# Top-p attention with graph walks, then a multi-head graph attention layer

A Trainium2 kernel in Tile, and a series of changes to it. Each change is traced through the code, then its result is given.

Layer 0 runs twice over 22 row tiles: TensorE forms attention logits in PSUM, ScalarE exponentiates them with row sums, a top-p search picks what counts, and `weigh` multiplies the transposed weights by the values. Adjacency walks, written as Python generators, run between the attention steps: `slot` advances the lists `going` and `doing`, the mixing of adjacency blocks, and the walk stream. Intermediate terms go to DRAM tiles `c1`, `c2` and `c3` and are loaded back by `beside`: the first walk adds the terms of `c1` in `after_walk0` and `last_rows`, and `finish` adds up those of `c2` and `c3`. Layer 1 then does masked multi-head attention in spans of up to eight tiles, and a flag computed on the chip selects a general version of layer 0 if the fast one does not hold. Tile derives the semaphores from the reads and writes of each tile, and the slots of each tag order the reuse of buffers.

## The inputs

The reference program's inputs, by name, type and shape:

~~~text
x: float32 [2708, 256]
adj: float32 [2708, 2708]
L0_gnn_W1: float32 [64, 256]
L0_gnn_W2: float32 [64, 64]
L0_gnn_W3: float32 [64, 256]
L0_gnn_U1: float32 [2, 256, 256]
L0_gnn_U2: float32 [2, 256, 256]
L0_gnn_ln_g: float32 [256]
L0_gnn_ln_b: float32 [256]
L1_gnn_W: float32 [4, 256, 64]
L1_gnn_a: float32 [4, 128, 1]
~~~

## The kernel

This version passes the check below. Parts that the changes do not touch are left out, as marked.

~~~python
from contextlib import ExitStack
import concourse.bass as bass
import concourse.tile as tile
from concourse import mybir
from concourse.masks import make_identity
from concourse._compat import with_exitstack
F32 = mybir.dt.float32
BF16 = mybir.dt.bfloat16
I32 = mybir.dt.int32
AF = mybir.ActivationFunctionType
ALU = mybir.AluOpType
AX = mybir.AxisListType
PSUM = bass.MemoryType.PSUM
P = 128
TOP_P = 0.9
LN_EPS = 1e-5
NEG_SLOPE = 0.2
CHUNK = 512
CHUNKS_0, SORTED_0 = 16, 56
CHUNKS_1, SORTED_1 = 28, 48
SEGS = 7
GUESS = (-15.51493, 1.904322, -0.01908268)
STEP = (0.8376, 6.606, 0.9177, 3.68, 3.28)
JUMP = (0.665, 13.0, 0.2)
NARROW = 26.0
SPEND_BETWEEN, SPEND_1 = 14, (12, 11, 11, 12, 11, 11)
HELD, WAITING = 6, 4
SIDE = 32
LN2 = 0.6931471805599453
Z_LOW, Z_HIGH = 1e-25, 1e30
# ... lines 31 to 47 left out
):
    nc = tc.nc
    N, D = x.shape
    DA = w1T.shape[1]
    STEPS = u1T.shape[0]
    H, _, FO = gat_w.shape
    DC = D // P
    NT = (N + P - 1) // P
# ... lines 56 to 59 left out
    HT = NT // 2
# ... lines 61 to 67 left out
    const = ctx.enter_context(tc.tile_pool(name="const", bufs=1))
    small = ctx.enter_context(tc.tile_pool(name="small", bufs=4))
# ... lines 70 to 80 left out
    HALF, PAIRS = D // 2, NT // 2
    xe = const.tile([P, NT, D + 2], F32, name="xe")
    for one in (HALF, D + 1):
        nc.gpsimd.memset(xe[:, :, one : one + 1], 1.0)
    wx = const.tile([P, DC, D + 2 * H], F32, name="wx")
    ident = const.tile([P, P], F32, name="ident")
    make_identity(nc, ident)
    minus_half = const.tile([P, 1], F32, name="minus_half")
    nc.gpsimd.memset(minus_half, -0.5)
    sb, tj, s_src = (const.tile([P, NT, H], F32, name=k) for k in ("sb", "tj", "s_src"))
    kept = ctx.enter_context(tc.tile_pool(name="kept", bufs=1, space=bass.MemoryType.DRAM))
    vd = [kept.tile([P, D], F32, name=f"v_{t}") for t in range(NT)]
    xd = kept.tile([P, NT, D], F32, name="xd")
    bad = const.tile([1, 1], I32, name="bad")
    g_sb = const.tile([P, D], F32, name="g_sb")
    b_sb = const.tile([P, D], F32, name="b_sb")
    LATE = 3
    x_late = const.tile([P, LATE, D], F32, name="x_late")
    engines = {nc.tensor.engine, nc.scalar.engine, nc.vector.engine, nc.gpsimd.engine}
    def load_x(dst):
        step = 4
        for t0 in range(0, NT, step):
            by_tile(dst[:, t0:, 0:D], x, t0, min(t0 + step, NT))
    def layernorm(dst, src, m):
        st = small.tile([P, 6], F32, name="ln_st")
        nc.vector.bn_stats(st[:m], src)
        mv = small.tile([P, 2], F32, name="ln_mv")
        nc.vector.bn_aggr(mv[:m], st[:m])
        ve = small.tile([P, 1], F32, name="ln_ve")
        nc.vector.tensor_scalar(ve[:m], mv[:m, 1:2], LN_EPS, None, op0=ALU.add)
        rs = small.tile([P, 1], F32, name="ln_rs")
# ... lines 112 to 116 left out
    def layernorm_beside(dst, src, m):
        col = {k: small.tile([P, 1], F32, name=f"lb_{k}")[:m] for k in ("nm", "sq", "rs", "nb")}
# ... lines 119 to 128 left out
    def sources(t, pool, room, queue=nc.sync, src=None):
        m = rows[t]
        src = xe[:m, t, 0:D] if src is None else src
        tp = room()
        for c in range(DC):
            nc.tensor.transpose(tp[:, c, :m], src[:, c * P : (c + 1) * P], ident[:m, :m])
        xT = pool.tile([P, DC, P], F32, name="xT")
        nc.scalar.copy(xT[:, :, :m], tp[:, 0:DC, :m])
        yield
        wp = room().rearrange("p a b -> p (a b)")
        for c in range(DC):
            nc.tensor.matmul(
                wp[:m, : D + 2 * H], xT[:, c, :m], wx[:, c, :],
                start=(c == 0), stop=(c == DC - 1),
            )
        nc.scalar.activation(sb[:m, t, :], wp[:m, D : D + H], AF.Exp)
        nc.scalar.activation(tj[:m, t, :], wp[:m, D : D + H], AF.Exp, scale=NEG_SLOPE - 1.0)
        nc.scalar.copy(s_src[:m, t, :], wp[:m, D + H : D + 2 * H])
        vt = pool.tile([P, D], F32, name="cs")
        for h in range(H):
            cols = slice(h * FO, (h + 1) * FO)
            nc.scalar.activation(
                vt[:m, cols], wp[:m, cols], AF.Copy, scale=sb[:m, t, h : h + 1]
            )
        queue.dma_start(vd[t][:m], vt[:m])
    def norms(t, hh, xt):
        m = rows[t]
        yield from layernorm(hh, hh, m)
        nc.gpsimd.tensor_mul(hh, hh, g_sb[:m])
        nc.gpsimd.tensor_add(hh, hh, xt[:m])
        yield
        yield from layernorm(hh, hh, m)
        yield
        yield
    GT = 8
    spans = [list(range(g, min(g + GT, NT))) for g in range(0, NT, GT)]
    GW = GT * rows[0]
    assert all(rows[t] == rows[span[0]] for span in spans for t in span)
    shared = [
        kept.tile([len(span) * H, rows[span[0]]], F32, name=f"shared{g}")
        for g, span in enumerate(spans)
    ]
    line = const.tile([GT * H, P], F32, name="line")
    def share(g, tr):
        span, m = spans[g], rows[spans[g][0]]
        k = len(span) * H
        nc.tensor.transpose(
            tr[:k, 0, :m],
            s_src[:m, span[0] : span[-1] + 1, :].rearrange("p t h -> p (t h)"), ident[:m, :m],
        )
        nc.scalar.activation(line[:k, :m], tr[:k, 0, :m], AF.Exp, scale=1.0 - NEG_SLOPE)
        nc.sync.dma_start(shared[g], line[:k, :m])
    def spread(g, r):
        lines = shared[g].rearrange("(t h) m -> h t m", h=H)
        n = len(spans[g]) * rows[spans[g][0]]
        for k in range(2):
            for h in range(2):
                nc.sync.dma_start(
                    r[k][:, h, :n].rearrange("p (t m) -> p t m", t=len(spans[g])),
                    lines[2 * k + h].partition_broadcast(P),
                )
    first = list(range(GT, NT - LATE)) + list(range(GT)) + list(range(NT - LATE, NT))
    def neighbours(g, j, adjp):
        parts = bars(g, j, adjp)
        next(parts)
        return next(parts)
    def bars(g, j, adjp):
        k = rows[j]
        i0, i1 = off[spans[g][0]], off[spans[g][-1] + 1]
        bar = adjp.tile([P, NT - HT, P], F32, name="blk")
        bar = bar.rearrange("p t d -> p (t d)")[:k, : i1 - i0]
        nc.sync.dma_start(bar, adjT[off[j] : off[j + 1], i0:i1])
        yield
        nc.scalar.activation(bar, bar, AF.Sign)
# ... lines 203 to 207 left out
    def room(pool):
        return [
            pool.tile([P, N], F32, name="e")[:, : 2 * GW].rearrange("p (h i) -> p h i", h=2)
            for _ in range(2)
        ]
    def turned(e, m, n, pool, ps, copy):
        grp = groups[n]
        tr = ps.tile([P, 4, P], F32, name="tr")
        for q, t in enumerate(grp):
            nc.tensor.transpose(
                tr[: rows[t], q, :m], e[:m, off[t] : off[t + 1]], ident[:m, :m]
            )
        eT = pool.tile([P, 4, P], F32, name="eT")
        k = rows[grp[0]]
        copy(eT[:k, : len(grp), :m], tr[:k, : len(grp), :m])
        return eT
    def weigh(acc, ahead, m, value, turn_next, between=None):
        for n, grp in enumerate(groups):
            eT, ahead = ahead, turn_next(n + 1)
            for q, t in enumerate(grp):
                nc.tensor.matmul(
                    acc, eT[: rows[t], q, :m], value(t),
                    start=(t == 0), stop=(t == NT - 1),
                )
            if between:
                between(n)
        return ahead
    def general_layer0():
        with ExitStack() as l0:
            rowp = l0.enter_context(tc.tile_pool(name="rowp", bufs=2))
            w0 = l0.enter_context(tc.tile_pool(name="w0", bufs=1))
            w1_sb = w0.tile([P, DC, DA], F32, name="w1_sb")
            w3_sb = w0.tile([P, DC, DA], F32, name="w3_sb")
            w2_sb = w0.tile([P, DA], F32, name="w2_sb")
            u_sb = w0.tile([P, STEPS, 2, DC, D], F32, name="u_sb")
# ... lines 243 to 251 left out
            NB = 24
            halves = w0.tile([P, NB], F32, name="halves")
            for k in range(NB):
                nc.gpsimd.memset(halves[:, k : k + 1], 2.0 ** (-k))
            keep = l0.enter_context(tc.tile_pool(name="keep", bufs=1))
            ep = l0.enter_context(tc.tile_pool(name="ep", bufs=2))
            wk = l0.enter_context(tc.tile_pool(name="wk", bufs=1))
            tpp = l0.enter_context(tc.tile_pool(name="tpp", bufs=4))
            adjp = l0.enter_context(tc.tile_pool(name="adjp", bufs=2))
            ps_lg = l0.enter_context(tc.tile_pool(name="ps_lg", bufs=2, space=PSUM))
            ps_tr = l0.enter_context(tc.tile_pool(name="ps_tr", bufs=2, space=PSUM))
            ps_ac = l0.enter_context(tc.tile_pool(name="ps_ac", bufs=2, space=PSUM))
            ps_sm = l0.enter_context(tc.tile_pool(name="ps_sm", bufs=2, space=PSUM))
            qT = keep.tile([P, N], F32, name="qT")
            kT = keep.tile([P, N], F32, name="kT")
            xf1 = keep.tile([P, NT, D], F32, name="xf1")
            xa1 = keep.tile([P, NT, D], F32, name="xa1")
            rinv = keep.tile([P, NT], F32, name="rinv")
            def project(s, t, src):
                m = rows[t]
                lo, hi = s * DA, (s + 1) * DA
                tp = ps_sm.tile([P, DC, P], F32, name="sm")
                for c in range(DC):
                    nc.tensor.transpose(tp[:, c, :m], src[:m, c * P : (c + 1) * P], ident[:m, :m])
                xT = rowp.tile([P, DC, P], F32, name="xT")
                nc.scalar.copy(xT[:, :, :m], tp[:, :, :m])
                pj = ps_sm.tile([P, 3, P], F32, name="sm")
# ... lines 279 to 284 left out
                h1 = rowp.tile([P, P], F32, name="h1")
# ... lines 286 to 291 left out
            def scores(s, t):
                m = rows[t]
                lo, hi = s * DA, (s + 1) * DA
                e = ep.tile([P, N], F32, name="e")
                for c0, w in chunks:
                    lg = ps_lg.tile([P, CHUNK], F32, name="lg")
# ... lines 298 to 302 left out
                nmx = small.tile([P, 1], F32, name="nmx")
                nc.vector.tensor_reduce(nmx[:m], e[:m], axis=AX.X, op=ALU.max, negate=True)
                z = small.tile([P, 1], F32, name="z")
                nc.scalar.activation(e[:m], e[:m], AF.Exp, bias=nmx[:m], accum_out=z[:m])
                tau = small.tile([P, 1], F32, name="tau")
                nc.vector.tensor_scalar(tau[:m], z[:m], TOP_P, None, op0=ALU.mult)
                return e, tau
            def top_p(t, e, tau):
                m = rows[t]
                cand = small.tile([P, 1], F32, name="cand")
                mass = small.tile([P, 1], F32, name="mass")
                hit = small.tile([P, 1], F32, name="hit")
                nc.vector.memset(cand, 2.0 ** (-15 + 8))
                def evaluate():
                    scr = wk.tile([P, N], F32, name="scr")
                    nc.vector.scalar_tensor_tensor(
                        scr[:m], e[:m], cand[:m], e[:m],
                        op0=ALU.is_ge, op1=ALU.mult, accum_out=mass[:m],
                    )
# ... lines 322 to 332 left out
                bits = small.tile([P, NB], F32, name="bits")
# ... lines 334 to 351 left out
                same = wk.tile([P, N], BF16, name="same")
                n_same = small.tile([P, 1], F32, name="n_same")
# ... lines 354 to 357 left out
                ntheta = small.tile([P, 1], F32, name="ntheta")
                nc.vector.tensor_scalar(ntheta[:m], theta[:m], -1.0, None, op0=ALU.mult)
                rth = small.tile([P, 1], F32, name="rth")
                nc.vector.reciprocal(rth[:m], theta[:m])
                above = small.tile([P, 1], F32, name="above")
# ... lines 363 to 365 left out
                need = small.tile([P, 1], F32, name="need")
# ... lines 367 to 369 left out
                count = wk.tile([P, N], F32, name="scr")
# ... lines 371 to 380 left out
                rden = small.tile([P, 1], F32, name="rden")
                nc.vector.reciprocal(rden[:m], mass[:m])
                return rden
            def attend(t, e, rden, cur, dst):
                m = rows[t]
                ac = ps_ac.tile([P, CHUNK], F32, name="ac")
                def turn_next(n):
                    return turned(e, m, n, tpp, ps_tr, nc.scalar.copy) if n < len(groups) else None
                weigh(ac[:m, :D], turn_next(0), m, lambda j: cur[: rows[j], j, 0:D], turn_next)
                nc.scalar.activation(dst, ac[:m, :D], AF.Copy, scale=rden[:m])
            def walk(s, t, dst):
                m = rows[t]
                blk = adjp.tile([P, NT, P], F32, name="blk")
                by_tile(blk[:, :, :m], adjT[:, off[t] : off[t + 1]])
                cur, w = (xe, D + 1) if s == 0 else (xf1, D)
                ac = ps_ac.tile([P, CHUNK], F32, name="ac")
# ... lines 397 to 402 left out
                if s == 0:
                    rsum = small.tile([P, 1], F32, name="rsum")
                    nc.vector.tensor_scalar(rsum[:m], ac[:m, D : D + 1], 1.0, None, op0=ALU.add)
                    nc.vector.reciprocal(r, rsum[:m])
                own = rowp.tile([P, D], F32, name="own")
                nc.vector.tensor_add(own[:m], ac[:m, :D], cur[:m, t, 0:D])
                nc.vector.tensor_scalar(dst, own[:m], r, None, op0=ALU.mult)
            def finish(t, xf2, xa2):
                m = rows[t]
                terms = (xf1[:m, t, :], xa1[:m, t, :], xf2[:m], xa2[:m])
                yT = rowp.tile([P, STEPS * 2 * DC, P], F32, name="yT")
                for n in range(STEPS):
                    tp = ps_sm.tile([P, 2 * DC, P], F32, name="sm")
                    for k in range(2):
                        for c in range(DC):
                            nc.tensor.transpose(
                                tp[:, k * DC + c, :m],
                                terms[2 * n + k][:, c * P : (c + 1) * P], ident[:m, :m],
                            )
                    nc.scalar.copy(yT[:, 2 * DC * n : 2 * DC * (n + 1), :m], tp[:, :, :m])
                zp = ps_ac.tile([P, CHUNK], F32, name="ac")
                us = u_sb.rearrange("p s k c e -> p (s k c) e")
                for n in range(STEPS * 2 * DC):
                    nc.tensor.matmul(
                        zp[:m, :D], yT[:, n, :m], us[:, n, :],
                        start=(n == 0), stop=(n == STEPS * 2 * DC - 1),
                    )
                xt = xe[:m, t, 0:D]
                hh = rowp.tile([P, D], F32, name="hh")
                nc.vector.tensor_add(hh[:m], zp[:m, :D], xt)
                list(layernorm(hh[:m], hh[:m], m))
                nc.vector.tensor_mul(hh[:m], hh[:m], g_sb[:m])
                nc.vector.tensor_add(hh[:m], hh[:m], b_sb[:m])
                nc.vector.tensor_add(hh[:m], hh[:m], xt)
                list(layernorm(xt, hh[:m], m))
            for t in range(NT):
                project(0, t, xe[:, t, 0:D])
            for s in range(STEPS):
                cur = xe if s == 0 else xa1
                ahead = scores(s, 0)
                for t in range(NT):
# ... lines 444 to 449 left out
                    else:
                        xf = rowp.tile([P, D], F32, name="xf2")
                        xa = rowp.tile([P, D], F32, name="xa2")
# ... lines 453 to 459 left out
            for t in range(NT):
                for _ in sources(t, rowp, lambda: ps_tr.tile([P, 4, P], F32, name="tr")):
                    pass
    def fast_layer0(ep, adjp):
        l0 = ExitStack()
        heldp, finp, rowp, tpp, w0, keep, sortp, keepb, wk = (
            l0.enter_context(tc.tile_pool(name=name, bufs=bufs))
# ... lines 467 to 471 left out
        BW = PAIRS * P
        ps_lg, ps_wk, ps_at, ps_tr = (
            l0.enter_context(tc.tile_pool(name=name, bufs=bufs, space=PSUM))
            for name, bufs in (("ps_lg", 2), ("ps_wk", 1), ("ps_at", 1), ("ps_tr", 1))
        )
        HN = N // 2
# ... lines 478 to 481 left out
        u_sb = w0.tile([P, 2, DC, STEPS, D], F32, name="u_sb")
        wkqk = w0.tile([P, DC, 3, DA], F32, name="wkqk")
        tmp = heldp.tile([P, D], F32, name="xa1")
        w1_raw = tmp[:, 0:P].rearrange("p (c e) -> p c e", c=DC)
        w2_sb = tmp[:DA, P : P + DA]
        w1_sb = heldp.tile([P, D], F32, name="xa1")[:DA].rearrange("p (c d) -> p c d", c=DC)
# ... lines 488 to 491 left out
        xm = keep.tile([P, NT, D], F32, name="xm")
# ... lines 493 to 498 left out
        def constant(name, value, width=1, pool=w0):
            c = pool.tile([P, width], F32, name=name)
            nc.gpsimd.memset(c, value)
            return c
# ... lines 503 to 507 left out
        place = w0.tile([P, 8], F32, name="place")
        for k in range(8):
            nc.gpsimd.memset(place[:, k : k + 1], float(k))
        facts = [
            [
                constant(f"fact{s}{k}", v, NT, const)
                for k, v in enumerate((1.0, 1.0, 0.0, float(sorted_[s]), 0.0))
            ]
            for s in range(STEPS)
        ]
        wants = const.tile([P, NT, SEGS], F32, name="wants")
        haves = const.tile([P, NT, SEGS], F32, name="haves")
        nc.gpsimd.memset(wants, 0.0)
        nc.gpsimd.memset(haves, 0.0)
        ba = keepb.tile([P, NT, D], F32, name="ba")
        qT = keep.tile([P, N], F32, name="qT")
        dram = l0.enter_context(tc.tile_pool(name="dram", bufs=1, space=bass.MemoryType.DRAM))
        c1 = [dram.tile([P, D], F32, name=f"c1_{t}") for t in range(NT)]
        c2 = [dram.tile([P, D], F32, name=f"c2_{t}") for t in range(NT)]
        c3 = {t: dram.tile([P, D], F32, name=f"c3_{t}") for t in range(NT - WAITING)}
        kT = [wk.tile([P, HN], F32, name="junk"), keep.tile([P, HN], F32, name="kT1")]
        rinv = keep.tile([P, NT], F32, name="rinv")
        BLOCKS = ("D11", "S2", "S3", "S1", "D22", "S4")
        mixed = {
            (key, i): dram.tile([P, PAIRS * rows[2 * i]], F32, name=f"{key}_{i}")
            for key in BLOCKS for i in range(PAIRS)
        }
        xmd = dram.tile([P, NT, D], F32, name="xmd")
        spare_u = u_sb[:, 0].rearrange("p c s d -> p (c s d)")
        p1, y1, y2 = (spare_u[:, k * HALF : (k + 1) * HALF] for k in range(3))
        u_rows = u_sb[:, 1].rearrange("p c s d -> p (c s) d")
        lines = [u_rows[:, k, :] for k in range(4)]
        lines += [spare_u[:, c : c + D] for c in (3 * HALF, 3 * HALF + D)]
        walking = []
        turns_taken = [0]
        def free_bank():
            if walking:
                return ps_lg.tile([P, 2, CHUNK], F32, name="lg")[:, 0].rearrange(
                    "p (a b) -> p a b", a=4
                )
            turns_taken[0] ^= 1
            return ps_wk.tile([P, CHUNK], F32, name=f"walk{turns_taken[0]}").rearrange(
                "p (a b) -> p a b", a=4
            )
        J_PARTS = ((0, 8, P), (8, PAIRS, 110))
        def compact(flat, m):
            return flat[:, : PAIRS * m].rearrange("p (j d) -> p j d", d=m)
        def new_block(m):
            blk = adjp.tile([P, NT - HT, P], F32, name="blk")
            return compact(blk.rearrange("p t d -> p (t d)"), m)
        def fetch(dst, t, odd):
            cols = adjT[:, off[t] : off[t + 1]]
            for j0, j1, k in J_PARTS:
                src = cols[off[2 * j0] : off[2 * j1]].rearrange(
                    "(j two p) d -> two p j d", two=2, p=k
                )
                nc.sync.dma_start(dst[:k, j0:j1, :], src[odd])
        def put(key, i, src):
            to = compact(mixed[key, i], rows[2 * i])
            for j0, j1, k in J_PARTS:
                nc.sync.dma_start(to[:k, j0:j1, :], src[:k, j0:j1, :])
        def get(key, i, dst):
            at = compact(mixed[key, i], rows[2 * i])
            for j0, j1, k in J_PARTS:
                nc.sync.dma_start(dst[:k, j0:j1, :], at[:k, j0:j1, :])
        def mixes():
            pieces_ = ((0, 4, P), (4, 8, P), (8, PAIRS, 110))
            def load(i):
                m = rows[2 * i]
                b11, b21, b22 = (new_block(m) for _ in range(3))
                both = wk.tile([P, 2 * BW], F32, name="scr")
                b12, n = compact(both[:, :BW], m), compact(both[:, BW:], m)
                if i == 0:
                    for b in (b11, b21, b22, b12):
                        nc.gpsimd.memset(b[:, :, 0:1], 0.0)
                for b, t, odd in (
                    (b11, 2 * i, 0), (b21, 2 * i + 1, 0), (b22, 2 * i + 1, 1), (b12, 2 * i, 1)
                ):
                    fetch(b, t, odd)
                return b11, b12, b21, b22, n
            for i in range(PAIRS):
                m = rows[2 * i]
                b11, b12, b21, b22, n = load(i)
                yield
                yield
                yield
                for key, b in (("D11", b11), ("D22", b22)):
                    nc.gpsimd.tensor_add(b[:m, i, :], b[:m, i, :], ident[:m, :m])
                    put(key, i, b)
                count = 0
                for key, dst, x0, x1, op in (
                    ("S3", n, b11, b21, ALU.subtract),
                    ("S1", b21, b21, b22, ALU.add),
                    ("S2", b11, b21, b11, ALU.subtract),
                    ("S4", b12, b12, b11, ALU.subtract),
                ):
                    for j0, j1, k in pieces_:
                        at = (slice(0, k), slice(j0, j1), slice(None))
                        nc.gpsimd.tensor_tensor(dst[at], x0[at], x1[at], op=op)
                        count += 1
                        if count % 2 == 0:
                            if j1 == PAIRS:
                                put(key, i, dst)
                            yield
                    if count % 2:
                        put(key, i, dst)
        def query_weights():
# ... lines 615 to 618 left out
            for c in range(DC):
# ... lines 620 to 623 left out
                nc.vector.tensor_copy(wkqk[:, c, 1], tr[:, 0, :DA])
        def project(s, c0, w, pj, xT, copy_q, copy_k):
            for lo, hi, h in ((c0, min(c0 + w, HN), 0), (max(c0, HN), c0 + w, 1)):
                if lo >= hi:
# ... lines 628 to 630 left out
                for c in range(DC):
# ... lines 632 to 634 left out
                    )
                copy_k(kT[s][here, lo - h * HN : hi - h * HN], pj[here, at])
                copy_q(qT[there, lo:hi], pj[there, at])
                nc.sync.dma_start(qT[here, lo:hi], qT[there, lo:hi])
        def turn(src, m, tp, copy, xT=None):
            if xT is None:
                xT = rowp.tile([P, DC, P], F32, name="xT")
            for c in range(DC):
                nc.tensor.transpose(
                    tp[:, c, :m], src[:m, c * P : (c + 1) * P], ident[:m, :m]
                )
            copy(xT[:, :, :m], tp[:, 0:DC, :m])
            return xT
        def scores(s, t):
            m = rows[t]
            cols = slice(off[t], off[t + 1])
            e = ep.tile([P, N], F32, name="e")
            halves = e.rearrange("p (h n) -> p h n", h=2)
            zp = small.tile([P, 3], F32, name="zp")
            for n, (c0, w) in enumerate(pieces):
                lg = ps_lg.tile([P, 2, CHUNK], F32, name="lg")
                for h in range(2):
                    part = slice(h * DA, (h + 1) * DA)
                    nc.tensor.matmul(
                        lg[:m, h, :w], qT[part, cols], kT[s][part, c0 : c0 + w],
                        start=True, stop=True,
                    )
                nc.scalar.activation(
                    halves[:m, :, c0 : c0 + w], lg[:m, :, :w], AF.Exp,
                    accum_out=zp[:m, n : n + 1],
                )
                if n == 1:
                    yield
            z = facts[s][0][:m, t : t + 1]
            nc.gpsimd.tensor_add(z, zp[:m, 0:1], zp[:m, 1:2])
            nc.gpsimd.tensor_add(z, z, zp[:m, 2:3])
            tau = new("tau", m)
            nc.gpsimd.tensor_scalar(tau, z, TOP_P, None, op0=ALU.mult)
            return e, z, tau
        def new(name, m):
            return small.tile([P, 1], F32, name=name)[:m]
        def tally(t, e, rth, func, name):
            m = rows[t]
            acc = new(name, m)
            junk = wk.tile([P, HN], F32, name="junk").bitcast(BF16)
            nc.scalar.activation(
                junk[:m], e[:m], func, scale=rth, bias=minus1[:m], accum_out=acc
            )
            return acc
# ... lines 684 to 715 left out
        def bound(t, e, z, tau, rth, sign, over):
# ... lines 717 to 733 left out
            scr = wk.tile([P, N], F32, name="scr")
# ... lines 735 to 740 left out
        def candidates(s, t, src):
            m = rows[t]
            size = -(-N // parts[s])
            cand = sortp.tile([P, CHUNKS_1, 8], F32, name="cand")[:m, : parts[s]]
            for n in range(parts[s]):
                if n == parts[s] // 2:
                    yield
                nc.vector.max(cand[:, n, :], src[:m, n * size : min(N, (n + 1) * size)])
            return cand
        def settle(s, t, e, cand, tau):
# ... lines 751 to 755 left out
            work = sortp.tile([P, CHUNKS_1 * 8], F32, name="work")[:m, : parts[s] * 8]
            top = sortp.tile([P, SORTED_0], F32, name="top")[:m, :want]
# ... lines 758 to 761 left out
            sums = sortp.tile([P, SORTED_0], F32, name="sums")[:m, :want]
# ... lines 763 to 773 left out
            if s:
                yield
                need = new("need", m)
                upto = small.tile([P, SEGS], F32, name="upto")[:m]
# ... lines 778 to 791 left out
                few = sortp.tile([P, SEGS, 8], F32, name="few")[:m]
                none = sortp.tile([P, SEGS, 8], F32, name="none")[:m]
# ... lines 794 to 802 left out
                key = wk.tile([P, N], F32, name="scr")
# ... lines 804 to 813 left out
        def search(s, t):
            e, z, tau = yield from scores(s, t)
            if s:
                seen = yield from survey(t, e, z, tau)
                src, rest = bound(t, e, z, tau, *seen)
            else:
                src, rest = e, tau
            yield
            cand = yield from candidates(s, t, src)
            yield
            ready[t] = e, (yield from settle(s, t, e, cand, rest))
        def halves_of(t, m):
            return xe[:m, t, :].rearrange("p (h c) -> p h c", h=2)[:, :, 0:HALF]
# ... lines 827 to 833 left out
        fourth = flat[:, 3 * PAIRS * HALF :]
        def operand(odd, cols, j0, j1):
            return xe[:, 2 * j0 : 2 * j1, :].rearrange("p (j two) c -> p j two c", two=2)[
                :, :, odd, cols
            ]
# ... lines 839 to 850 left out
        MOVING = {
# ... lines 852 to 859 left out
        PRODUCTS = {
# ... lines 861 to 863 left out
        THREE, TWO, FIRST = (1, 6, 5, 2, 7, 3, 4), (1, 6, 2, 7, 5, 4, 3), (1, 2, 6, 5, 7, 3, 4)
        BETWEEN = 3
        def order_of(s, i):
            return THREE if s == 0 and i < BETWEEN else FIRST if (s, i) == (1, 0) else TWO
        def walks():
# ... lines 869 to 881 left out
            def beside(s, t):
                m = rows[t]
                if s and t >= NT - LATE:
                    ca = x_late[:, t - NT + LATE, :]
                    nc.gpsimd.memset(ca[:, 0:1], 0.0)
                else:
                    ca = finp.tile([P, D], F32, name="ca", bufs=4)
                if not s:
                    nc.sync.dma_start(ca[:m], c1[t][:m])
                    return ca, None
                cb = finp.tile([P, D], F32, name="cb")
                nc.sync.dma_start(ca[:m], x[off[t] : off[t + 1], :])
                nc.sync.dma_start(cb[:m], c2[t][:m])
                if t in c3:
                    assert t in stored
                    held[t] = finp.tile([P, D], F32, name="cc")
                    nc.sync.dma_start(held[t][:m], c3[t][:m])
                return ca, cb
            AHEAD = 3
            blocks = [load(at) for at in range(AHEAD)]
            walking.append(True)
            yield
            last_bank = 1
            for at, (s, i, n) in enumerate(queue):
                a, b = 2 * i, 2 * i + 1
                m = rows[a]
                _, name, chain = PRODUCTS[n]
                while s and (
                    owing & {(t, 0) for t in (NT - 2, NT - 1)} or (at % 7 > 1 and blending)
                ):
                    yield True
                blk = blocks.pop(0)
                if at + AHEAD < len(queue):
                    blocks.append(load(at + AHEAD))
                if at % 7 == 0:
                    use, over = {}, set()
                    xa, xb = (rowp.tile([P, D + 1], F32, name="xw", bufs=4) for _ in range(2))
                    if order_of(s, i) is THREE:
                        home = dict(zip("XYZW", ((7 * i + k) % 3 for k in (0, 1, 2, 6))))
                    else:
                        k = 1 if last_bank == 0 else 0
                        home = dict(X=k, Y=1 - k, Z=k, W=1 - k)
                if at % 7 == (3 if s else 0):
                    aside = {t: beside(s, t) for t in (a, b)}
                start = chain not in use
                if start:
                    pool, label = (ps_wk, f"walk{home[chain]}") if home[chain] < 2 else (ps_at, "att")
                    use[chain] = pool.tile([P, CHUNK], F32, name=label)
                w = HALF + 1 if s == 0 and n in (1, 2, 5) else HALF
                ac = use[chain][:m, :w]
                last_bank = home[chain]
                for j in range(PAIRS):
                    k = rows[2 * j]
                    nc.tensor.matmul(
                        ac, blk[:k, j, :], MOVING[name](j, k, w),
                        start=start and j == 0, stop=j == PAIRS - 1, skip_group_check=True,
                    )
                    if j == PAIRS - 1:
# ... lines 940 to 995 left out
        def reblend():
# ... lines 997 to 1002 left out
            for name in ("T1", "T4"):
                for part in J_PARTS:
                    blend(name, *part)
            blending.clear()
        def early_bar(j):
            parts = bars(0, j, adjp)
            next(parts)
            yield
            yield
            yield
            early.append(next(parts))
        def after_walk0(t, xw, ca, _):
            m = rows[t]
            yield
            nc.gpsimd.tensor_scalar(xw, xw, rinv[:m, t : t + 1], None, op0=ALU.mult)
            nc.gpsimd.tensor_add(xw, xw, ca[:m])
            yield
            nc.sync.dma_start(xmd[:m, t], xw)
            rows_kept.append(t)
        def last_rows(t, xw, ca, h):
            m, cols = rows[t], slice(h * HALF, (h + 1) * HALF)
            yield
            nc.gpsimd.tensor_scalar(
                xw[:, cols], xw[:, cols], rinv[:m, t : t + 1], None, op0=ALU.mult
            )
            nc.gpsimd.tensor_add(halves_of(t, m)[:, h, :], xw[:, cols], ca[:m, cols])
            owing.remove((t, h))
        pair = []
        def after_attention0(t, xa):
            m = rows[t]
            yield
            if t % 2 == 0:
                pair[:] = [rowp.tile([P, DC, 2 * P], F32, name="xT2", bufs=1)]
# ... lines 1036 to 1045 left out
        def terms1(t, xT):
            m = rows[t]
            cy = free_bank().rearrange("p a b -> p (a b)")
            for c in range(DC):
                nc.tensor.matmul(
                    cy[:m], xT[:, c, :], u_sb[:, 0, c].rearrange("p s e -> p (s e)"),
                    start=(c == 0), stop=(c == DC - 1),
                )
            cs = rowp.tile([P, D], F32, name="cs")
            nc.scalar.copy(cs[:m], cy[:m, 0:D])
            nc.scalar.copy(
                halves_of(t, m), cy[:m, D : 2 * D].rearrange("p (h c) -> p h c", h=2)
            )
            nc.sync.dma_start(c1[t][:m], cs[:m])
        def terms2(t, xT):
            m = rows[t]
            cy = free_bank().rearrange("p a b -> p (a b)")
            for c in range(DC):
                nc.tensor.matmul(
                    cy[:m], xT[:, c, :m], u_sb[:, 1, c].rearrange("p s e -> p (s e)"),
                    start=(c == 0), stop=(c == DC - 1),
                )
            cs = rowp.tile([P, D], F32, name="cs")
            nc.scalar.copy(cs[:m], cy[:m, 0:D])
            nc.scalar.copy(ba[:m, t, :], cy[:m, D : 2 * D])
            nc.sync.dma_start(c2[t][:m], cs[:m])
        def finish(t, xw, ca, cb):
            m = rows[t]
            yield
            nc.scalar.activation(xw, xw, AF.Copy, scale=rinv[:m, t : t + 1])
            while t not in held or (t >= NT - LATE and not walked):
                yield
            late = t >= NT - LATE
            xt = xe[:m, t, 0:D] if late else lines[t % len(lines)][:m]
            nc.gpsimd.tensor_add(xt, ca[:m], cb[:m])
            nc.gpsimd.tensor_add(xt, xt, xw)
            nc.gpsimd.tensor_add(xt, xt, held.pop(t)[:m])
            nc.gpsimd.tensor_add(ca[:m], ca[:m], b_sb[:m])
            if not late:
                yield
                yield from norms(t, xt, ca)
                yield from sources(t, rowp, free_bank, src=xt)
                nc.sync.dma_start(xd[:m, t], xt)
        going, doing, stored, owing = [], [], set(), set()
        early, walked, blending, begun, rows_kept = [], [], [], [], []
        ready, held = {}, {}
        stream, mixing = walks(), mixes()
        owed = [0]
        def advance(parts):
            for g in list(parts):
                if next(g, parts) is parts:
                    parts.remove(g)
        def slot(spend, begin=None):
            advance(going)
            if begin and begin[1] < NT:
                going.append(search(*begin))
                next(going[-1])
            advance(doing)
            if begun:
                next(mixing, None)
            owed[0] += spend
            while owed[0] > 0:
                owed[0] -= 1
                if next(stream, True):
                    break
        def step(s, cur, spend):
            turned_first = None
            for t in range(NT):
                m = rows[t]
                e, rden = ready[t]
                ac = ps_at.tile([P, CHUNK], F32, name="att")
                if s == 0 and t == NT - 1:
                    list(mixing)
                if s and t == NT - 2:
                    share(0, free_bank())
                if s and t == NT - 1:
                    ahead.extend(room(ep))
                    spread(0, ahead)
                def between(n):
                    last = n == len(groups) - 1
                    if last:
                        xa = heldp.tile([P, D], F32, name="xa1")
                        nc.scalar.activation(xa[:m], ac[:m, :D], AF.Copy, scale=rden)
                        if s and t in c3:
                            nc.scalar.dma_start(c3[t][:m], xa[:m])
                            stored.add(t)
                        elif s:
                            held[t] = xa
                        else:
                            doing.append(after_attention0(t, xa))
                    if (s, t) == (0, NT - 1):
                        for name, at in (("T3", 1), ("T2", 2), ("T1", 2), ("T4", 4)):
                            if n == at:
                                for part in J_PARTS:
                                    blend(name, *part)
                        if last:
                            next(stream)
                    slot(spend[n], (s, t + 3) if n == len(groups) - 2 else None)
                def turn_next(n):
                    u = t + n // len(groups)
                    if u == NT:
                        return None
                    return turned(ready[u][0], rows[u], n % len(groups), tpp, ps_tr, nc.scalar.copy)
# ... lines 1149 to 1153 left out
        def layer1_weights():
            tmp = wk.tile([P, N], F32, name="scr")
# ... lines 1156 to 1177 left out
        def turn_x(grp):
            k = rows[grp[0]]
            w, c0 = k * len(grp), off[grp[0]]
            tp = ps_lg.tile([P, 2, CHUNK], F32, name="lg")
# ... lines 1182 to 1221 left out
        def verdict(room):
            good = small.tile([P, 2, NT], F32, name="good")
            for s, r in enumerate(sorted_):
                z, nxt, most, above, left = facts[s]
                ok, more = good[:, s, :], small.tile([P, NT], F32, name="more")
# ... lines 1227 to 1261 left out
            total = small.tile([P, 1], F32, name="total")
# ... lines 1263 to 1274 left out
    def layer1(ep, adjp, r=None, verdict=None, early=()):
        l1 = ExitStack()
        DEEP = 3
        pp, rp, *pj, keep, keep_first = (
            l1.enter_context(tc.tile_pool(name=name, bufs=bufs))
# ... lines 1280 to 1284 left out
        ps_u = l1.enter_context(tc.tile_pool(name="ps_u", bufs=2, space=PSUM))
        ps_v = [
            [
                l1.enter_context(tc.tile_pool(name=f"ps_v{k}{c}", bufs=1, space=PSUM))
# ... lines 1289 to 1292 left out
        def bank(k, c):
            return ps_v[k][c].tile([P, CHUNK], F32, name=f"acc{k}_{c}")
        v = {}
        for t in reversed(first):
            v[t] = (keep_first if t in first[:4] else keep).tile([P, H, FO], F32, name=f"v{t}")
        def aux():
            return ps_u.tile([P, H, P], F32, name="aux")
        def settle(g, t, val, den, u, last):
# ... lines 1301 to 1305 left out
            rden = small.tile([P, H], F32, name="rden")
# ... lines 1307 to 1309 left out
            res = pp.tile([P, H, FO], F32, name="res", bufs=5)
# ... lines 1311 to 1327 left out
            o = pp.tile([P, D], F32, name="o")[:m]
            if last:
                st = small.tile([P, 6], F32, name="ln_st")[:m]
                mv = small.tile([P, 2], F32, name="ln_mv")[:m]
                ve, rs, nb = (small.tile([P, 1], F32, name=f"ln_{k}")[:m] for k in ("ve", "rs", "nb"))
# ... lines 1333 to 1359 left out
        def mask(n):
            if n < len(order):
                g, _, j = order[n]
                if g == 0:
                    (nc.sync if n < DEEP else nc.scalar).dma_start(
                        v[j][: rows[j]].rearrange("p h o -> p (h o)"), vd[j][: rows[j]]
                    )
                masks[n] = early[n] if n < len(early) else neighbours(g, j, adjp)
        def weights(n):
            if n < len(order):
                g, _, j = order[n]
                k, gw = rows[j], off[spans[g][-1] + 1] - off[spans[g][0]]
                probs[n] = [pj[n % DEEP].tile([P, GW], F32, name=f"pt{h}") for h in range(H)]
                bar = masks.pop(n)
                for h, pt in enumerate(probs[n]):
# ... lines 1375 to 1377 left out
                    )
        def values(n, heads, these=None):
            g, at, j = order[n]
            k, at = rows[j], dict(start=(at == 0), stop=(at == NT - 1), skip_group_check=True)
            for c, (c0, w) in list(enumerate(cuts[g]))[these or slice(None)]:
                for h in heads:
                    for o in range(0, FO, SIDE):
# ... lines 1385 to 1388 left out
                        )
        def denominators(n, these=None):
            g, at, j = order[n]
            k, at = rows[j], dict(start=(at == 0), stop=(at == NT - 1), skip_group_check=True)
            for c, (c0, w) in list(enumerate(cuts[g]))[these or slice(None)]:
                for h in range(H):
# ... lines 1395 to 1398 left out
                    )
        def begin(t, val, den, home):
            new = settle(len(spans) - 1, t, val, den, home, True)
            next(new)
            step_on()
            running.append(new)
        def step_on():
            running[:] = [p for p in running[::-1] if next(p, running) is not running][::-1]
# ... lines 1407 to 1426 left out
        def prepared(t):
# ... lines 1428 to 1430 left out
            h2 = pp.tile([P, D], F32, name="h2", bufs=LATE)[:m]
            for src, dst in ((hh, h2), (h2, hh)):
# ... lines 1433 to 1435 left out
                st = small.tile([P, 6], F32, name="ln_st")[:m]
                mv = small.tile([P, 2], F32, name="ln_mv")[:m]
                ve, rs, nb = (small.tile([P, 1], F32, name=f"ln_{k}")[:m] for k in ("ve", "rs", "nb"))
# ... lines 1439 to 1455 left out
        def beside(g, i):
            for part in list(late):
                if part[0] > 0:
                    part[0] -= 1
                elif next(part[1], late) is late:
                    late.remove(part)
            for part in list(running):
                if next(part, running) is running:
                    running.remove(part)
            if fast and (g, i) == (0, 12):
                nc.gpsimd.memset(xe[:, 0 : NT - LATE, 0:1], 0.0)
                for t0, t1 in ((0, 16), (16, NT - LATE)):
                    nc.sync.dma_start(
                        xe[: rows[t0], t0:t1, 0:D], xd[: rows[t0], t0:t1, :]
                    )
            if rest and i >= 2 and i % 2 == 0:
                running.append(settle(*rest.pop(0)[:4], aux(), False))
                next(running[-1])
            if i == NT // 2 and g + 1 < len(spans):
                share(g + 1, aux())
                if g % 2:
                    targets[g + 1] = room(ep)
                else:
                    targets[g + 1] = [rp.tile([P, 2, GW], F32, name=f"r{q}") for q in range(2)]
                spread(g + 1, targets[g + 1])
# ... lines 1481 to 1484 left out
        for n in range(0, len(order), 2):
# ... lines 1486 to 1495 left out
            if last:
                val = pp.tile([P, 2, GW], F32, name="val", bufs=1)
                den = pp.tile([P, GW], F32, name="den", bufs=1)
# ... lines 1499 to 1523 left out
    with ExitStack() as both:
        adjp = both.enter_context(tc.tile_pool(name="adjp", bufs=3))
        ep = both.enter_context(tc.tile_pool(name="ep", bufs=3))
# ... lines 1527 to 1530 left out
    with tc.If(flag > 0):
        general_layer0()
        with ExitStack() as again:
            adjp = again.enter_context(tc.tile_pool(name="adjp", bufs=3))
            ep = again.enter_context(tc.tile_pool(name="ep", bufs=3))
            layer1(ep, adjp)
_ARGS = [
# ... lines 1538 to 1550 left out
_OUT = ((2708, 256), "float32")
def kernel(**inputs):
# ... lines 1553 to 1559 left out
    for name, source, order in _ARGS:
# ... lines 1561 to 1563 left out
        args.append(
            nc.dram_tensor(
# ... lines 1566 to 1570 left out
    args.append(nc.dram_tensor("out_0_dram", shape, dt, kind="ExternalOutput").ap())
# ... lines 1572 to 1576 left out
~~~

## The check

Each version is built for the chip and then run in the instruction-level simulator with its race detector on. The run must end, and the outputs must be finite and agree with the reference within bounds. A version can fail by a data race (a PSUM bank conflict among them), a semaphore race, a deadlock, NaN or inf, wrong values, a read of memory that it has not written, or a refusal by the build. The simulator fills memory that was never written with NaN and refuses most reads of bytes that still belong to an earlier tile. Tile gives a tile its slot at its first write; tiles of one tag take their slots in the order in which the code first writes them, while other ready work may be reordered; a deadlock over slots is found when the kernel is built.

## Change 1, to the kernel above

~~~diff
--- before.py
+++ after.py
@@ -1056,7 +1056,7 @@
             nc.scalar.copy(
                 halves_of(t, m), cy[:m, D : 2 * D].rearrange("p (h c) -> p h c", h=2)
             )
-            nc.sync.dma_start(c1[t][:m], cs[:m])
+            nc.gpsimd.dma_start(c1[t][:m], cs[:m])
         def terms2(t, xT):
             m = rows[t]
             cy = free_bank().rearrange("p a b -> p (a b)")
@@ -1068,7 +1068,7 @@
             cs = rowp.tile([P, D], F32, name="cs")
             nc.scalar.copy(cs[:m], cy[:m, 0:D])
             nc.scalar.copy(ba[:m, t, :], cy[:m, D : 2 * D])
-            nc.sync.dma_start(c2[t][:m], cs[:m])
+            nc.gpsimd.dma_start(c2[t][:m], cs[:m])
         def finish(t, xw, ca, cb):
             m = rows[t]
             yield
@@ -1127,7 +1127,7 @@
                         xa = heldp.tile([P, D], F32, name="xa1")
                         nc.scalar.activation(xa[:m], ac[:m, :D], AF.Copy, scale=rden)
                         if s and t in c3:
-                            nc.scalar.dma_start(c3[t][:m], xa[:m])
+                            nc.gpsimd.dma_start(c3[t][:m], xa[:m])
                             stored.add(t)
                         elif s:
                             held[t] = xa
~~~

The stores of `cs` into `c1[t]` and `c2[t]`, and of `xa` into `c3[t]`, are now issued from the GpSimd queue instead of the sync and scalar queues. Two things are to be checked: whether every load of `c1`, `c2` and `c3` in `beside` still waits for its store to land, and whether GpSimd's stream, now waiting on `cs` and `xa`, forms no cycle over the `cs` and `xa1` slots.

`terms1` and `terms2` write `c1[t]` and `c2[t]`, and `between` writes `c3[t]` for the 18 tiles of `range(NT - WAITING)`. All are tiles of the pool `dram`. `beside` loads them on `nc.sync`, and `assert t in stored` keeps each load of `c3[t]` behind its store in the code. The change moves no line, and Tile ties the read-after-write edge to the tile, whatever queue issues the store. The Trainium skill's page "DMA: Bandwidth & Descriptors" says that sharing a queue does not order two DMAs and that the full completion semaphore does, so the wait that protects these loads does not rest on the queue. The stores are plain F32 copies out of SBUF, which GpSimd may issue.

`cs` is written by `nc.scalar.copy(cs[:m], cy[:m, 0:D])` and read only by the store in the same call, with no `yield` between. In step 1, for `t in c3`, `xa` is written by the activation and read by the store just below it. For the data of these stores GpSimd therefore waits only for ScalarE work that stands ahead of the store, and each such slot is freed by a store that stands ahead of the next claim. No wait points forward, so no circle closes.

Verdict: it passes the check.

Result: the version passed the check.

## Change 2, to the kernel above

~~~diff
--- before.py
+++ after.py
@@ -650,24 +650,39 @@
             cols = slice(off[t], off[t + 1])
             e = ep.tile([P, N], F32, name="e")
             halves = e.rearrange("p (h n) -> p h n", h=2)
-            zp = small.tile([P, 3], F32, name="zp")
+            zp = small.tile([P, 4], F32, name="zp")
+            one_visit = begun and not walking
+            def logits(home, h, c0, w):
+                part = slice(h * DA, (h + 1) * DA)
+                nc.tensor.matmul(
+                    home, qT[part, cols], kT[s][part, c0 : c0 + w], start=True, stop=True
+                )
             for n, (c0, w) in enumerate(pieces):
+                if one_visit and n == 2:
+                    homes = [free_bank().rearrange("p a b -> p (a b)")[:m, :w] for _ in range(2)]
+                    for h, home in enumerate(homes):
+                        logits(home, h, c0, w)
+                    yield
+                    for h, home in enumerate(homes):
+                        nc.scalar.activation(
+                            halves[:m, h, c0 : c0 + w], home, AF.Exp,
+                            accum_out=zp[:m, n + h : n + h + 1],
+                        )
+                    continue
                 lg = ps_lg.tile([P, 2, CHUNK], F32, name="lg")
                 for h in range(2):
-                    part = slice(h * DA, (h + 1) * DA)
-                    nc.tensor.matmul(
-                        lg[:m, h, :w], qT[part, cols], kT[s][part, c0 : c0 + w],
-                        start=True, stop=True,
-                    )
+                    logits(lg[:m, h, :w], h, c0, w)
                 nc.scalar.activation(
                     halves[:m, :, c0 : c0 + w], lg[:m, :, :w], AF.Exp,
                     accum_out=zp[:m, n : n + 1],
                 )
-                if n == 1:
+                if n == 1 and not one_visit:
                     yield
             z = facts[s][0][:m, t : t + 1]
             nc.gpsimd.tensor_add(z, zp[:m, 0:1], zp[:m, 1:2])
             nc.gpsimd.tensor_add(z, z, zp[:m, 2:3])
+            if one_visit:
+                nc.gpsimd.tensor_add(z, z, zp[:m, 3:4])
             tau = new("tau", m)
             nc.gpsimd.tensor_scalar(tau, z, TOP_P, None, op0=ALU.mult)
             return e, z, tau
@@ -883,7 +898,6 @@
                 m = rows[t]
                 if s and t >= NT - LATE:
                     ca = x_late[:, t - NT + LATE, :]
-                    nc.gpsimd.memset(ca[:, 0:1], 0.0)
                 else:
                     ca = finp.tile([P, D], F32, name="ca", bufs=4)
                 if not s:
~~~

While `begun` is set and `walking` is empty, `scores` puts its third piece in two `free_bank` banks and reads them after a yield; the `x_late` memset in `beside` goes. Two things are to be checked: whether the `walk0` and `walk1` slots pass on without a cycle across that yield, and whether `x_late` is safely loaded, and fully written where read, without the memset.

`one_visit` and both `free_bank()` calls are evaluated in the same visit, so `walking` is empty for all three. `turns_taken[0] ^= 1` gives the two homes different tags, one `walk0` and one `walk1`, each a single slot of `ps_wk`. Both are first written by `logits` before the `yield`. After it, the two activations read them, and these need no new slot: `e` and `zp` were first written at `n == 0`. In this kernel no other generator requests a bank in between, and the reads need only matmuls already issued. No circle closes. The sums go to columns 2 and 3 of `zp`, and column 3 is added only `if one_visit`.

`x_late` is the only tile of its tag in `const`, and no printed line touches it before the load, so the DMA takes the slot. `ca[:m]` receives all `D` columns of its 110 rows, and `finish` reads `ca[:m]`. The memset alone covered only column 0 of rows 110 to 127, whose other columns no printed line writes, so no row that could be read whole is lost.

Verdict: it passes the check.

Result: the version passed the check.

## Change 3, to the kernel above

This one passes the check and is taken as given; later changes start from it.

~~~diff
--- before.py
+++ after.py
@@ -178,10 +178,10 @@
         )
         nc.scalar.activation(line[:k, :m], tr[:k, 0, :m], AF.Exp, scale=1.0 - NEG_SLOPE)
         nc.sync.dma_start(shared[g], line[:k, :m])
-    def spread(g, r):
+    def spread(g, r, these=(0, 1)):
         lines = shared[g].rearrange("(t h) m -> h t m", h=H)
         n = len(spans[g]) * rows[spans[g][0]]
-        for k in range(2):
+        for k in these:
             for h in range(2):
                 nc.sync.dma_start(
                     r[k][:, h, :n].rearrange("p (t m) -> p t m", t=len(spans[g])),
@@ -205,10 +205,10 @@
             own = bar[:, off[j] - i0 : off[j + 1] - i0]
             nc.vector.tensor_tensor(own, own, ident[:k, :k], op=ALU.max)
         yield bar
-    def room(pool):
+    def room(pool, count=2):
         return [
             pool.tile([P, N], F32, name="e")[:, : 2 * GW].rearrange("p (h i) -> p h i", h=2)
-            for _ in range(2)
+            for _ in range(count)
         ]
     def turned(e, m, n, pool, ps, copy):
         grp = groups[n]
@@ -526,7 +526,7 @@
         c2 = [dram.tile([P, D], F32, name=f"c2_{t}") for t in range(NT)]
         c3 = {t: dram.tile([P, D], F32, name=f"c3_{t}") for t in range(NT - WAITING)}
         kT = [wk.tile([P, HN], F32, name="junk"), keep.tile([P, HN], F32, name="kT1")]
-        rinv = keep.tile([P, NT], F32, name="rinv")
+        rinv = const.tile([P, NT], F32, name="rinv")
         BLOCKS = ("D11", "S2", "S3", "S1", "D22", "S4")
         mixed = {
             (key, i): dram.tile([P, PAIRS * rows[2 * i]], F32, name=f"{key}_{i}")
@@ -923,6 +923,10 @@
                         home = dict(X=k, Y=1 - k, Z=k, W=1 - k)
                 if at % 7 == (3 if s else 0):
                     aside = {t: beside(s, t) for t in (a, b)}
+                    for t in (a, b):
+                        if s and t >= NT - LATE:
+                            doing.append(early_sums(t, *aside[t]))
+                            next(doing[-1])
                 start = chain not in use
                 if start:
                     pool, label = (ps_wk, f"walk{home[chain]}") if home[chain] < 2 else (ps_at, "att")
@@ -1016,7 +1020,8 @@
             yield
             nc.gpsimd.tensor_scalar(xw, xw, rinv[:m, t : t + 1], None, op0=ALU.mult)
             nc.gpsimd.tensor_add(xw, xw, ca[:m])
-            yield
+            for _ in range(3 if t < NT - 6 else 1):
+                yield
             nc.sync.dma_start(xmd[:m, t], xw)
             rows_kept.append(t)
         def last_rows(t, xw, ca, h):
@@ -1069,24 +1074,38 @@
             nc.scalar.copy(cs[:m], cy[:m, 0:D])
             nc.scalar.copy(ba[:m, t, :], cy[:m, D : 2 * D])
             nc.sync.dma_start(c2[t][:m], cs[:m])
+        def early_sums(t, ca, cb):
+            m = rows[t]
+            for _ in range(3):
+                yield
+            nc.gpsimd.tensor_add(cb[:m], cb[:m], ca[:m])
+            nc.gpsimd.tensor_add(ca[:m], ca[:m], b_sb[:m])
+            while t not in held:
+                yield
+            summed[t] = held.pop(t)
+            nc.gpsimd.tensor_add(summed[t][:m], summed[t][:m], cb[:m])
         def finish(t, xw, ca, cb):
             m = rows[t]
             yield
             nc.scalar.activation(xw, xw, AF.Copy, scale=rinv[:m, t : t + 1])
-            while t not in held or (t >= NT - LATE and not walked):
-                yield
             late = t >= NT - LATE
-            xt = xe[:m, t, 0:D] if late else lines[t % len(lines)][:m]
+            if late:
+                while t not in summed or not walked:
+                    yield
+                nc.gpsimd.tensor_add(xe[:m, t, 0:D], summed[t][:m], xw)
+                return
+            while t not in held:
+                yield
+            xt = lines[t % len(lines)][:m]
             nc.gpsimd.tensor_add(xt, ca[:m], cb[:m])
             nc.gpsimd.tensor_add(xt, xt, xw)
             nc.gpsimd.tensor_add(xt, xt, held.pop(t)[:m])
             nc.gpsimd.tensor_add(ca[:m], ca[:m], b_sb[:m])
-            if not late:
-                yield
-                yield from norms(t, xt, ca)
-                yield from sources(t, rowp, free_bank, src=xt)
-                nc.sync.dma_start(xd[:m, t], xt)
-        going, doing, stored, owing = [], [], set(), set()
+            yield
+            yield from norms(t, xt, ca)
+            yield from sources(t, rowp, free_bank, src=xt)
+            nc.sync.dma_start(xd[:m, t], xt)
+        going, doing, stored, owing, summed = [], [], set(), set(), {}
         early, walked, blending, begun, rows_kept = [], [], [], [], []
         ready, held = {}, {}
         stream, mixing = walks(), mixes()
@@ -1097,10 +1116,10 @@
                     parts.remove(g)
         def slot(spend, begin=None):
             advance(going)
+            advance(doing)
             if begin and begin[1] < NT:
                 going.append(search(*begin))
                 next(going[-1])
-            advance(doing)
             if begun:
                 next(mixing, None)
             owed[0] += spend
@@ -1116,11 +1135,11 @@
                 ac = ps_at.tile([P, CHUNK], F32, name="att")
                 if s == 0 and t == NT - 1:
                     list(mixing)
-                if s and t == NT - 2:
+                if s and t == NT - 3:
                     share(0, free_bank())
-                if s and t == NT - 1:
-                    ahead.extend(room(ep))
-                    spread(0, ahead)
+                if s and t >= NT - 2:
+                    ahead.extend(room(ep, 1))
+                    spread(0, ahead, (len(ahead) - 1,))
                 def between(n):
                     last = n == len(groups) - 1
                     if last:
~~~

## Change 4, on top of change 3

~~~diff
--- before.py
+++ after.py
@@ -526,7 +526,7 @@
         c2 = [dram.tile([P, D], F32, name=f"c2_{t}") for t in range(NT)]
         c3 = {t: dram.tile([P, D], F32, name=f"c3_{t}") for t in range(NT - WAITING)}
         kT = [wk.tile([P, HN], F32, name="junk"), keep.tile([P, HN], F32, name="kT1")]
-        rinv = const.tile([P, NT], F32, name="rinv")
+        rinv = keep.tile([P, NT], F32, name="rinv")
         BLOCKS = ("D11", "S2", "S3", "S1", "D22", "S4")
         mixed = {
             (key, i): dram.tile([P, PAIRS * rows[2 * i]], F32, name=f"{key}_{i}")
~~~

The tile `rinv` is allocated from the pool `keep` of `fast_layer0` again instead of from `const`. Two things are to be checked: whether every read of `rinv` in `after_walk0`, `last_rows` and `finish` is issued before `keep` is closed, and whether no later tile takes the bytes of `rinv` while such a read is outstanding.

`after_walk0` and `last_rows` read a column of `rinv` in a `tensor_scalar` on `xw`. `finish` reads one in `nc.scalar.activation(xw, xw, AF.Copy, scale=rinv[:m, t : t + 1])`, right after its first `yield`. For a late tile the loop `while t not in summed or not walked` comes only after that, and the add behind the loop reads `xw` again. `xw` is a tile of `rowp`, and `rowp` and `keep` are entered together through `l0.enter_context` on one `ExitStack`. Wherever `xw` may still be used, `keep` is therefore open too, and each read of `rinv` is issued inside its lifetime.

`rinv` has a tag of its own in `keep`, so no other tile of that pool takes its slot. Once `l0` is closed, a tile of `layer1` on those bytes waits for the release of `rinv`, which depends on all 22 columns' readers. Those readers need `xw` and `rinv`, both from layer 0, and `layer1` names no `rinv`, so that wait leads nowhere back. The 88 bytes per partition only move from `const` to `keep`, and the sum during layer 0 stays the same.

Verdict: it passes the check.

Result: the version passed the check.
